# A change to a kernel

A Trainium2 kernel in raw Bass. Each change is traced through the code before it is run; then its result is given, and at the end why.

## The inputs

From the reference program:

~~~python
kernel_name = 'mk_xattn_ffn_d2_seqx_r4_824b05'
~~~

The reference program's inputs, by name, type and shape:

~~~text
x: float32 [16, 100, 256]
ctx_1024: float32 [16, 361, 256]
L0_xattn_Wq: float32 [256, 256]
L0_xattn_bq: float32 [256]
L0_xattn_Wk: float32 [256, 256]
L0_xattn_bk: float32 [256]
L0_xattn_Wv: float32 [256, 256]
L0_xattn_bv: float32 [256]
L0_xattn_Wo: float32 [256, 256]
L0_xattn_bo: float32 [256]
L0_ffn_gate_w: float32 [8, 256]
L0_ffn_expert_bias: float32 [8]
L0_ffn_w_up: float32 [8, 352, 256]
L0_ffn_w_down: float32 [8, 256, 352]
L0_ffn_shared_w_up: float32 [352, 256]
L0_ffn_shared_w_down: float32 [256, 352]
L1_xattn_W_q: float32 [256, 256]
L1_xattn_W_k: float32 [256, 256]
L1_xattn_W_v: float32 [256, 256]
L1_xattn_W_o: float32 [256, 256]
L1_ffn_weight: float32 [256, 256]
L1_ffn_bias: float32 [256]
~~~

## The kernel

This version passes the check below. Parts that the changes do not touch are left out, as marked.

~~~python
import concourse.bass as bass
from concourse import mybir
from contextlib import ExitStack
F32 = mybir.dt.float32
BF16 = mybir.dt.bfloat16
I32 = mybir.dt.int32
ALU = mybir.AluOpType
ACT = mybir.ActivationFunctionType
AX = mybir.AxisListType
BATCH, TOK, KEYS, DM = 16, 100, 361, 256
NH, HD = 16, 16
P = 128
KC = DM // P
HPC = P // HD
ROWS = NH * TOK
NT = -(-ROWS // P)
LAST_ROWS = ROWS - (NT - 1) * P
NG = -(-NT // 2)
KCH = [(c * P, min(P, KEYS - c * P)) for c in range(-(-KEYS // P))]
# ... lines 20 to 30 stand in the diff
NHC = len(HCH)
HPADDED = NHC * P
# ... lines 33 to 39 left out
PICKED = 1.0e30
TICKS = 4 * NG
# ... lines 42 to 47 stand in the diff
    def n(self, per_batch, more=0):
        return self.off * per_batch + more
class Step:
    def __init__(self, off):
        self.off = off
    def batch(self, lag):
        b = self.off - lag
        return Batch(b) if 0 <= b < BATCH else None
FIRST_STEP, LAST_STEP = -1, 18
def wait(eng, sem, value):
    if value > 0:
        eng.wait_ge(sem, value)
class Bank:
    def __init__(self, full, free, plan):
        self.full, self.free, self.plan = full, free, plan
    def before(self, step, use):
        n = 0
        for j in range(FIRST_STEP, step.off):
            n += sum(0 <= j - lag < BATCH for _, lag in self.plan)
        for u, lag in self.plan:
            if u == use:
                break
            n += 0 <= step.off - lag < BATCH
        return n
    def wait_free(self, eng, step, use):
        wait(eng, self.free, self.before(step, use))
    def wait_full(self, eng, step, use):
        wait(eng, self.full, self.before(step, use) + 1)
    def wait_read(self, eng, step, use):
        wait(eng, self.free, self.before(step, use) + 1)
def attention_ffn_kernel(nc, a, out):
    with ExitStack() as ctx:
        def sb(name, shape, dt=F32):
            return ctx.enter_context(nc.sbuf_tensor(name, shape, dt))
        def sem(name):
            return ctx.enter_context(nc.semaphore(name))
        WNAMES = ["wq0", "wk0", "wv0", "wo0", "wq1", "wk1", "wv1", "wo1"]
        W = {n: sb(n + "_sb", [P, KC, DM]) for n in WNAMES}
        bq0, bk0, bv0 = (sb(n + "_sb", [P, KC]) for n in ("bq0", "bk0", "bv0"))
        bo0, bff = (sb(n + "_sb", [TOK, DM]) for n in ("bo0", "bff"))
        ebias = sb("ebias_sb", [TOK, NE])
# ... lines 89 to 95 stand in the diff
        w_down = sb("w_down_sb", [P, NE, NHC, DM], BF16)
        sw_up = sb("sw_up_sb", [P, KC, HPADDED])
        sw_down = sb("sw_down_sb", [P, NHC, DM])
        w_ff_q = sb("w_ff_q", [P, KC, DM])
        X = [sb(f"Xin{q}", [TOK, DM]) for q in (0, 1)]
# ... lines 101 to 103 left out
        mv = sb("mv", [TOK, 4, 2])
        rstd = sb("rstd", [TOK, 4])
# ... lines 106 to 113 stand in the diff
        V1 = [sb(f"V1_{q}", [P, NKC, NH, VW]) for q in (0, 1)]
        KP, KS = sb("KP", [P, KC, KEYS]), sb("KS", [P, KC, KEYS])
# ... lines 116 to 122 stand in the diff
        V8 = sb("V8", [P, 2, TOPK_ROUNDS, 8])
        nb0 = sb("nb0", [P, NR])
        nb1 = sb("nb1", [P, NT])
        PT0, PT1 = sb("PT0", [P, NKC, ROWS]), sb("PT1", [P, NKC, ROWS])
# ... lines 127 to 141 left out
        XE = sb("XE", [TOK, NE, DM], BF16)
        XET = sb("XET", [P, NE, KC, TOK], BF16)
# ... lines 144 to 146 left out
        WQW.append(H2[:, :, :].rearrange("p c n -> p (c n)")[:, 0:2 * KC * DM].bitcast(F32))
        HS, HS2 = sb("HS", [P, NHC, TOK]), sb("HS2", [P, NHC, TOK])
        qs = sb("qs", [P, 3, 2 * NB])
# ... lines 150 to 158 stand in the diff
        zeroed = sem("zeroed")
        x_loaded, ctx_loaded, ctx1_loaded, stored = sem("x_loaded"), sem("ctx_loaded"), sem("ctx1_loaded"), sem("stored")
        moe_staged, moe_cast = sem("moe_staged"), sem("moe_cast")
        wff_loaded, wff_scaled, wff_rounded, wff_binade = sem("wff_loaded"), sem("wff_scaled"), sem("wff_rounded"), sem("wff_binade")
        wff_y, wff_full, wff_ready = sem("wff_y"), sem("wff_full"), sem("wff_ready")
        dve_chain, gp_chain = sem("dve_chain"), sem("gp_chain")
        sp_settled = sem("sp_settled")
        pe_settled, dve_settled, gp_settled = sem("pe_settled"), sem("dve_settled"), sem("gp_settled")
# ... lines 167 to 172 stand in the diff
        mv_ready = [sem(f"mv_ready{n}") for n in range(4)]
        xn_ready = [sem(f"xn_ready{n}") for n in range(4)]
        x1_ready, xb_ready, x3b_ready = sem("x1_ready"), sem("xb_ready"), sem("x3b_ready")
        qb0_ready, qb1_ready, k1_ready = sem("qb0_ready"), sem("qb1_ready"), sem("k1_ready")
        k1_swapped, q1_swapped = sem("k1_swapped"), sem("q1_swapped")
# ... lines 178 to 209 stand in the diff
            return NR - 1 if t == NT - 1 else t % (NR - 1)
        def r_of(t):
# ... lines 212 to 221 stand in the diff
                ("rope_c", rope_c), ("rope_s", rope_s)]
        N_LATE = len(LATE) + 3
        N_ZEROED = 1
        MOE_STAGES = 4
        EH = NE // 2
# ... lines 227 to 272 left out
            def settle():
                sp.sem_inc(sp_settled, 1)
# ... lines 275 to 338 left out
        def _(pe):
            def mm(o, l, r, start=True, stop=True):
                return nc.tensor.matmul(o, l, r, start=start, stop=stop)
            def settle():
                pe.sem_inc(pe_settled, 1)
            def project(rhs_of, lhs_of, o):
# ... lines 345 to 384 stand in the diff
                    last = nc.tensor.transpose(C[0:TOK, q * P:(q + 1) * P], CT[:, q, :], ident[:, :])
                last.then_inc(done, 1)
            def transposed(bank, ps, st, use, src, n=TOK):
                bank.wait_free(pe, st, use)
                for c in range(KC):
                    last = nc.tensor.transpose(ps[:, c * TOK:(c + 1) * TOK], src[:, c * P:(c + 1) * P], ident[0:n, 0:n])
                last.then_inc(bank.full, 1)
            def keys(bank, ps, st, use, w, m, cx):
                bank.wait_free(pe, st, use)
                return project(lambda c: cx[:, c, :], lambda c: W[w][:, c, m * P:(m + 1) * P], ps[:, 0:KEYS])
            def values(bank, ps, st, use, w, c, cx):
# ... lines 396 to 446 stand in the diff
                    if st.off == 1:
                        pe.wait_ge(moe_cast, MOE_STAGES)
# ... lines 449 to 451 left out
                for n, x in enumerate(UPS[u]):
                    e, h = x // NHC, x % NHC
                    last = project(lambda c: XET[:, e, c, :], lambda c: w_up[:, c, e, h * P:(h + 1) * P], PA[:, n * TOK:(n + 1) * TOK])
# ... lines 455 to 463 left out
            def work(st, k):
# ... lines 465 to 564 left out
                if tail:
# ... lines 566 to 568 left out
                    if k == 26:
                        B.wait_read(pe, st, "xqT")
                        B.wait_free(pe, st, "ff")
                        project(lambda c: w_ff_q[:, c, :], lambda c: XNT[3][:, c, :], PB[0:TOK, 0:DM]).then_inc(B.full, 1)
            def step(st):
                prep, att0, mid, att1, tail = (st.batch(x) for x in (-1, 0, 1, 2, 3))
                if st.off == 1:
# ... lines 576 to 622 stand in the diff
        @block.scalar
        def _(act):
            def read(bank, st, use, pairs, func=ACT.Copy):
                bank.wait_full(act, st, use)
                for n, (dst, src, bias) in enumerate(pairs):
                    last = nc.scalar.activation(dst, src, func if bias is None else ACT.Identity, **({} if bias is None else {"bias": bias}))
                last.then_inc(bank.free, 1)
            def read_tokens(bank, ps, st, use, dst, bias=None):
                if bias is None:
                    read(bank, st, use, [(dst[:, :, :], ps[:, 0:KC * TOK].rearrange("p (c n) -> p c n", c=KC), None)])
                else:
                    read(bank, st, use, [(dst[:, c, :], ps[:, c * TOK:(c + 1) * TOK], bias[:, c:c + 1]) for c in range(KC)])
# ... lines 635 to 648 stand in the diff
            def hidden_units(st, u):
                if u >= 2:
                    square(st, u - 2)
                n = len(UPS[u])
                wait(act, h_ready, st.batch(1).n(len(UPS), max(u - 2, 0)))
                read(A, st, f"up{u}", [(HR[u % 3][:, 0:n, :], PA[:, 0:n * TOK].rearrange("p (c n) -> p c n", c=n), None)], ACT.Relu)
            def work(st, k):
                prep, att0, mid, att1, tail = (st.batch(x) for x in (-1, 0, 1, 2, 3))
# ... lines 657 to 731 left out
                if st.off == 0 and k in (3, 7, 11, 15):
# ... lines 733 to 735 left out
                    if part < 2:
                        for c in range(KC):
                            last = nc.scalar.activation(w_up[:, c, es, 0:HID], stage_up[:, c], ACT.Copy)
                    else:
                        nc.scalar.activation(w_down[:, es, 0:2, :], stage_down[:, :, 0:2, :], ACT.Copy)
                        last = nc.scalar.activation(w_down[0:HCH[2][1], es, 2, :], stage_down[0:HCH[2][1], :, 2, :], ACT.Copy)
# ... lines 742 to 775 stand in the diff
        @block.vector
        def _(dve):
# ... lines 778 to 784 left out
            def settle():
                dve.sem_inc(dve_settled, 1)
# ... lines 787 to 799 left out
            def side(st, h):
# ... lines 801 to 865 left out
                if prep:
                    if h == 16:
                        dve.wait_ge(x_loaded, prep.n(16, 16))
# ... lines 869 to 879 stand in the diff
                        marks["w"] = link(nc.vector.tensor_reduce(qs[:, 0, :], WQW[0].rearrange("p (b k) -> p b k", k=BLK), AX.X, ALU.max,
                                                                  apply_absolute_value=True))
# ... lines 882 to 893 left out
            def gating(st, q):
# ... lines 895 to 915 left out
                if q == 51:
                    linked(marks["g"])
                    wait(dve, xe1_ready, mid.n(1))
                    nc.vector.scalar_tensor_tensor(gates[:, :], gmark[:, 0:NE], 0.5 * PICKED, gsc[:, :], ALU.is_ge, ALU.mult).then_inc(gates_ready, 1)
            def step(st):
                b = st.batch(0)
                for g in range(NG):
                    tiles = [t for t in (2 * g, 2 * g + 1) if t < NT]
                    for r in range(TOPK_ROUNDS):
# ... lines 925 to 935 stand in the diff
                                    settle()
# ... lines 937 to 947 left out
                        gating(st, 4 * k + 1)
# ... lines 949 to 956 stand in the diff
                                    settle()
# ... lines 958 to 960 left out
                                if r == 0:
                                    ins.then_inc(s0_read, 1)
# ... lines 963 to 982 left out
        def _(gp):
# ... lines 984 to 990 left out
            def settle():
                gp.sem_inc(gp_settled, 1)
            def layer_norm(b, x, n, free=None):
                gp.wait_ge(mv_ready[n], b.n(1, 1))
# ... lines 995 to 998 left out
                linked(m)
# ... lines 1000 to 1019 stand in the diff
                    if mid and k == 8:
# ... lines 1021 to 1040 stand in the diff
                            link(nc.gpsimd.tensor_tensor(KP[:, :, :], KP[:, :, :], rope_c[:, :].unsqueeze(1).to_broadcast([P, KC, KEYS]), ALU.mult))
                        if k == 26:
                            gp.wait_ge(q1_swapped, mid.n(32, 32))
                            c = rope_c[:, 0:TOK].unsqueeze(1).to_broadcast([P, KC, TOK])
                            s = rope_s[:, 0:TOK].unsqueeze(1).to_broadcast([P, KC, TOK])
                            link(nc.gpsimd.tensor_tensor(QR[:, 0], QR[:, 0], c, ALU.mult))
                            linked(link(nc.gpsimd.tensor_tensor(QR[:, 1], QR[:, 1], s, ALU.mult)))
# ... lines 1048 to 1057 stand in the diff
                            nc.gpsimd.tensor_tensor(HS2[:, :, :], HS[:, :, :], HS[:, :, :], ALU.mult).then_inc(hs_ready, 1)
                        if k == 13:
                            gp.wait_ge(gates_ready, mid.n(1, 1))
                            settle()
                            for e in range(EH, NE):
                                last = nc.gpsimd.tensor_scalar(XE[:, e, :], XN[1][:, :], gates[:, e:e + 1], 1.0, ALU.mult, ALU.mult)
                            last.then_inc(xe1_ready, 1)
# ... lines 1065 to 1068 left out
                    if tail:
# ... lines 1070 to 1077 left out
                        if k == 14 and att1:
                            gp.wait_ge(binade_ready, tail.n(1, 1))
# ... lines 1080 to 1082 left out
                    if prep:
                        if k == 9:
                            layer_norm(prep, X[prep.par][:, :], 0)
                        if k in (17, 23):
# ... lines 1087 to 1094 stand in the diff
                                gp.wait_ge(late_loaded, 16 * N_LATE)
                            nc.gpsimd.tensor_tensor(X[prep.par][:, :], X[prep.par][:, :], bo0[:, :], ALU.add).then_inc(xb_ready, 1)
                    if st.off == 0:
                        if k == 2:
                            gp.wait_ge(wff_scaled, 1)
                            scaled(WQW[0], P, KC * DM, WQW[0][:, :], wff_y)
                        if k == 5:
                            gp.wait_ge(wff_binade, 1)
                        if 5 <= k < 15:
                            on_grid(nc.gpsimd, link, linked, marks, WQW, P, KC * DM, wff_rounded, [k - 5])
                if chain[0]:
                    linked(chain[0])
                    gp.sem_clear(gp_chain)
                chain[0] = 0
# ... lines 1109 to 1117 stand in the diff
            nc.gpsimd.tensor_copy(ident16[:, :], ident[:, :]).then_inc(zeroed, 1)
            gp.wait_ge(zeroed, 1)
            run_steps(gp, step)
def _rope_tables():
# ... lines 1122 to 1124 left out
    angle = np.outer(np.arange(KEYS, dtype=np.float32), inv).astype(np.float32)
    d = np.arange(P) % HD
# ... lines 1127 to 1150 stand in the diff
    nc = bacc.Bacc("TRN2", target_bir_lowering=False, num_devices=1)
    aps = {k: nc.dram_tensor(f"in_{k}", v.shape, mybir.dt.from_np(v.dtype), kind="ExternalInput").ap() for k, v in data.items()}
# ... lines 1153 to 1156 left out
~~~

## The check

Each version is built for the chip and then run in the instruction-level simulator with its race detector on. The run must end, and the outputs must be finite and agree with the reference within bounds. A version can fail by a data race, a semaphore race, a deadlock, NaN or inf, wrong values, a read of memory that it has not written, or a refusal by the build. The simulator fills memory that was never written with NaN and refuses most reads of bytes that still belong to an earlier tile.

## Change 1, to the kernel above

~~~diff
--- before.py
+++ after.py
@@ -20,11 +20,13 @@
 NKC = len(KCH)
 KPAD = NKC * P
 VW = HD + 1
-HALF0 = HPC * TOK
-SEAM = HALF0 // P
-H0_COLS = (SEAM + 1) * P
-H1_PAD = HALF0 - SEAM * P
-H1_COLS = ROWS - SEAM * P
+HPG = 4
+NGR = NH // HPG
+GP = HPG * HD
+GROWS = HPG * TOK
+PIECES = GROWS // P
+REST = GROWS - PIECES * P
+HALF = 2 * PIECES
 TOPK_ROUNDS = 4
 NE, HID = 8, 352
 HCH = [(c * P, min(P, HID - c * P)) for c in range(-(-HID // P))]
@@ -42,6 +44,8 @@
 CG = 32
 PER_Q = P // CG
 NQ = NH // PER_Q
+QUADS = [(0, 4, 1, 5), (8, 12, 9, 13), (2, 6, 10, 14), (3, 7, 11, 15)]
+QUAD_OF_PAIR = {1: 0, 4: 1, 5: 2, 6: 3}
 class Batch:
     def __init__(self, off):
         self.off, self.par = off, off % 2
@@ -89,7 +93,7 @@
         gate_w = sb("gate_sb", [P, KC, NE])
         ident = sb("ident_sb", [P, P])
         ident16 = sb("ident16", [P, P], BF16)
-        headmask = sb("headmask_sb", [P, HPC])
+        headmask = sb("headmask_sb", [P, HPG + KC * NGR])
         rope_c, rope_s = sb("rope_c_sb", [P, KEYS]), sb("rope_s_sb", [P, KEYS])
         minus_half = sb("minus_half", [P, 1])
         w_up = sb("w_up_sb", [P, KC, NE, HPADDED], BF16)
@@ -106,8 +110,8 @@
         XN = [sb(f"XN{n}", [TOK, DM]) for n in range(4)]
         XNT = [sb(f"XNT{n}", [P, KC, TOK]) for n in range(4)]
         QT = sb("QT", [P, KC, TOK])
-        QB0 = [sb(f"QB0_{h}", [P, (H0_COLS, H1_COLS)[h]]) for h in (0, 1)]
-        QB1 = [sb(f"QB1_{h}", [P, (H0_COLS, H1_COLS)[h]]) for h in (0, 1)]
+        QB0, QB1 = sb("QB0", [P, KC, GROWS]), sb("QB1", [P, KC, GROWS])
+        QL0, QL1 = sb("QL0", [P, KC, NGR * REST]), sb("QL1", [P, KC, NGR * REST])
         K0 = [sb(f"K0_{q}", [P, KC, KEYS]) for q in (0, 1)]
         K1 = sb("K1", [P, KC, KEYS])
         V0 = [sb(f"V0_{q}", [P, NKC, NH, VW]) for q in (0, 1)]
@@ -116,7 +120,7 @@
         QR = sb("QR", [P, 2, KC, TOK])
         NR = 5
         R = [sb(f"R{n}", [P, KEYS]) for n in range(NR)]
-        E = [sb(f"E{n}", [P, KEYS]) for n in range(2)]
+        E = [sb(f"E{n}", [P, KEYS]) for n in range(4)]
         ER = [sb(f"ER{n}", [P, KEYS]) for n in range(2)]
         WT = [sb(f"WT{n}", [P, KPAD]) for n in range(2)]
         E1 = [sb(f"E1_{n}", [P, KPAD]) for n in range(2)]
@@ -150,9 +154,8 @@
         QW = [sb(f"QW{n}", [TOK, DM]) for n in range(4)]
         def pb(name):
             return ctx.enter_context(nc.psum_tensor(name, [P, 512], F32))
-        S0 = [pb("S0a"), pb("S0b")]
-        S1 = pb("S1")
-        TB = pb("TB")
+        S0 = ctx.enter_context(nc.psum_tensor("S0", [P, 2, 512], F32))
+        S1 = ctx.enter_context(nc.psum_tensor("S1", [P, 2, 512], F32))
         C0, C1 = pb("C0"), pb("C1")
         PA, PB = pb("PA"), pb("PB")
         early_loaded, late_loaded = sem("early_loaded"), sem("late_loaded")
@@ -167,6 +170,7 @@
         s0_full, v1_ready, s0_read, nb0_ready = sem("s0_full"), sem("v1_ready"), sem("s0_read"), sem("nb0_ready")
         r_ready, e0_ready, er_ready, w0_ready = sem("r_ready"), sem("e0_ready"), sem("er_ready"), sem("w0_ready")
         s1_full, nb1_ready, e1_ready = sem("s1_full"), sem("nb1_ready"), sem("e1_ready")
+        t0_full, pt0_ready, t1_full, pt1_ready = sem("t0_full"), sem("pt0_ready"), sem("t1_full"), sem("pt1_ready")
         c0_full, c1_full, cx0_ready, cx1_ready = sem("c0_full"), sem("c1_full"), sem("cx0_ready"), sem("cx1_ready")
         c_cleared = sem("c_cleared")
         ct0_ready, ct1_ready, c0_turned, c1_turned = sem("ct0_ready"), sem("ct1_ready"), sem("c0_turned"), sem("c1_turned")
@@ -178,32 +182,20 @@
         gates_ready = sem("gates_ready")
         xe0_ready, xe1_ready, hs_ready, h_ready = sem("xe0_ready"), sem("xe1_ready"), sem("hs_ready"), sem("h_ready")
         scale_ready, y_ready, binade_ready, xd_ready, x4_ready = sem("scale_ready"), sem("y_ready"), sem("binade_ready"), sem("xd_ready"), sem("x4_ready")
-        LAST_AT = 2
-        def pt0_of(k):
-            if k == LAST_AT:
-                return (NT - 1, 1)
-            return (k // 2 - 2, 0) if k % 2 and k > 3 else None
-        def pt1_of(k):
-            return k // 2 - 1 if k % 2 == 0 and 0 < k // 2 <= NT else None
-        plan_a, plan_b, plan_t = [], [], []
+        plan_a, plan_b = [], []
         plan_a += [("v1_0", 1), ("cx1T", 3), ("cx0T", 1), ("v1_1", 1), ("k1b", 1), ("xn1T", 1), ("sh_up", 1), ("v0_1", -1), ("q0", -1),
                    ("xeT0", 1)]
         plan_a += [(f"up{x}", 1) for x in range(len(UPS))] + [("k0a", -1), ("k0b", -1), ("xn2T", 1), ("q1", 1)]
         plan_b += [("k1a", 1), ("out1", 3), ("out0", 1), ("gate", 1), ("xn0T", -1), ("v1_2", 1), ("xeT1", 1), ("moe", 1),
                    ("v0_2", -1), ("v0_0", -1), ("xqT", 3), ("ff", 3)]
-        for k in range(TICKS):
-            if pt0_of(k):
-                plan_t.append((("pt0", pt0_of(k)[0]), pt0_of(k)[1]))
-            if pt1_of(k) is not None:
-                plan_t.append((("pt1", pt1_of(k)), 2))
         A = Bank(sem("bank_a_full"), sem("bank_a_read"), plan_a)
         B = Bank(sem("bank_b_full"), sem("bank_b_read"), plan_b)
-        T = Bank(sem("bank_t_full"), sem("bank_t_read"), plan_t)
         def rows_of(t):
             return LAST_ROWS if t == NT - 1 else P
-        def quads_of(t):
-            done = lambda u: (ROWS if u == NT - 1 else (u + 1) * P) // (PER_Q * TOK)
-            return range(done(t - 1) if t else 0, done(t))
+        def tiles_of(g):
+            return range(2 * g, min(2 * g + 2, NT))
+        def place_of(t):
+            return 2 * (t // HALF) + t % 2, t % HALF // 2
         def turned(C):
             return C[0:TOK, 0:NQ * P].rearrange("p (h d) -> p h d", h=NH)
         def turn(t):
@@ -212,10 +204,12 @@
             return R[turn(t)]
         def nb0_of(t):
             return nb0[0:rows_of(t), turn(t):turn(t) + 1]
-        def s1_bank(st, t):
-            return S1 if st.batch(0) or t % 2 == 0 else S0[0]
-        def alt(b, t):
-            return (b.par + t) % 2
+        def s1_banks(st, g):
+            return S1 if st.batch(0) or g % 2 == 0 else S0
+        def e1_of(st, t):
+            return E1[t % 2] if st.batch(0) or t // 2 % 2 == 0 else WT[t % 2]
+        def ebuf(b, t):
+            return (b.par + t // 2) % 2 * 2 + t % 2
         EARLY = [("wq0", W["wq0"]), ("wk0", W["wk0"]), ("wv0", W["wv0"]), ("bq0", bq0), ("bk0", bk0), ("ident", ident), ("headmask", headmask)]
         LATE = [("wo0", W["wo0"]), ("wq1", W["wq1"]), ("wk1", W["wk1"]), ("wv1", W["wv1"]),
                 ("wo1", W["wo1"]), ("bv0", bv0), ("bo0", bo0), ("bff", bff), ("ebias", ebias), ("gate", gate_w),
@@ -345,40 +339,89 @@
                 for c in range(KC):
                     last = mm(o, lhs_of(c), rhs_of(c), start=(c == 0), stop=(c == KC - 1))
                 return last
-            def scores(ps, QB, K, t):
-                n = rows_of(t)
-                if t < SEAM:
-                    parts = [0]
-                elif t == SEAM:
-                    parts = [0, 1]
+            def scores(ps, QB, QL, K, t):
+                if t == NT - 1:
+                    n = rows_of(t)
+                    for c in range(KC):
+                        last = mm(ps[0:n, 0:KEYS], QL[:, c, :], K[:, c, :], start=(c == 0), stop=(c == KC - 1))
+                    return last
+                grp, piece = place_of(t)
+                c, p0 = grp // 2, grp % 2 * GP
+                return mm(ps[0:P, 0:KEYS], QB[p0:p0 + GP, c, piece * P:(piece + 1) * P], K[p0:p0 + GP, c, :])
+            def scores0(b, g):
+                if g in (0, PIECES):
+                    pe.wait_ge(qb0_ready, b.n(KC, 2 if g else 1))
+                wait(pe, s0_read, b.n(NT, 2 * g))
+                wait(pe, e0_ready, b.n(NT, 2 * g))
+                wait(pe, pt0_ready, b.n(NG, g - 1))
+                for t in tiles_of(g):
+                    scores(S0[:, t % 2, :], QB0, QL0, K0[b.par], t).then_inc(s0_full, 1)
+            def transposes(ps, src_of, g, full):
+                for t in tiles_of(g):
+                    n = rows_of(t)
+                    if n != P:
+                        settle()
+                    for c in range(NKC):
+                        last = nc.tensor.transpose(ps[:, t % 2, c * P:c * P + n], src_of(t)[0:n, c * P:(c + 1) * P], ident[0:n, 0:n])
+                last.then_inc(full, 1)
+            def transposes0(st, g):
+                b, now = st.batch(0 if g < NG - 1 else 1), st.batch(0)
+                if b:
+                    if now:
+                        u = 2 * (g + 2 if g < NG - 1 else 1)
+                        pe.wait_ge(s0_read, now.n(NT, min(u, NT)))
+                        pe.wait_ge(e0_ready, now.n(NT, min(u, NT)))
+                    pe.wait_ge(w0_ready, b.n(NT, min(2 * g + 2, NT)))
+                    transposes(S0, lambda t: WT[t % 2], g, t0_full)
+            def transposes1(st, g):
+                b = st.batch(2)
+                pe.wait_ge(e1_ready, b.n(NT, min(2 * g + 2, NT)))
+                transposes(s1_banks(st, g), lambda t: e1_of(st, t), g, t1_full)
+            def weighted(b, g, C, PT, V, full):
+                q = QUAD_OF_PAIR[g]
+                for c, (_, kn) in enumerate(KCH):
+                    for j, h in enumerate(QUADS[q]):
+                        r0 = h // HPG * GROWS + h % HPG * TOK
+                        last = mm(C[j * CG:j * CG + VW, q * TOK:(q + 1) * TOK], V[b.par][0:kn, c, h, :],
+                                  PT[0:kn, c, r0:r0 + TOK], start=(c == 0), stop=(c == NKC - 1))
+                if q == NQ - 1:
+                    last.then_inc(full, 1)
+            def weighted0(st, g):
+                b = st.batch(0 if g < NG - 1 else 1)
+                if b and g in QUAD_OF_PAIR:
+                    if QUAD_OF_PAIR[g] == 0:
+                        wait(pe, cx0_ready, b.n(1))
+                        if not st.batch(1):
+                            B.wait_read(pe, Step(st.off - 1), "v0_0")
+                            B.wait_read(pe, Step(st.off - 1), "v0_2")
+                            A.wait_read(pe, Step(st.off - 1), "v0_1")
+                    pe.wait_ge(pt0_ready, b.n(NG, g + 1))
+                    weighted(b, g, C0, PT0, V0, c0_full)
+            def weighted1(st, g):
+                b = st.batch(2)
+                if g in QUAD_OF_PAIR:
+                    if QUAD_OF_PAIR[g] == 0:
+                        wait(pe, cx1_ready, b.n(1))
+                        if not st.batch(1):
+                            A.wait_read(pe, Step(st.off - 1), "v1_1")
+                            B.wait_read(pe, Step(st.off - 1), "v1_2")
+                    pe.wait_ge(pt1_ready, b.n(NG, g + 1))
+                    weighted(b, g, C1, PT1, V1, c1_full)
+            def scores1(st, g):
+                b = st.batch(2)
+                if g in (0, PIECES):
+                    pe.wait_ge(qb1_ready, b.n(KC, 2 if g else 1))
+                    pe.wait_ge(k1_ready, b.n(KC, 2 if g else 1))
+                if st.batch(0):
+                    wait(pe, pt1_ready, b.n(NG, g))
                 else:
-                    parts = [1]
-                for h in parts:
-                    r0 = t * P - (SEAM * P if h else 0)
-                    last = mm(ps[0:n, 0:KEYS], QB[h][:, r0:r0 + n], K[:, h, :], start=(h == parts[0]), stop=(h == parts[-1]))
-                return last
-            def scores0(b, t):
-                if t in (0, SEAM):
-                    pe.wait_ge(qb0_ready, b.n(KC, 2 if t else 1))
-                wait(pe, e0_ready, b.n(NT, t - 1))
-                wait(pe, s0_read, b.n(NT, t - 1))
-                scores(S0[alt(b, t)], QB0, K0[b.par], t).then_inc(s0_full, 1)
-            def transposes(st, use, src, n):
-                T.wait_free(pe, st, use)
-                if n != P:
-                    settle()
-                for c in range(NKC):
-                    last = nc.tensor.transpose(TB[:, c * P:c * P + n], src[0:n, c * P:(c + 1) * P], ident[0:n, 0:n])
-                last.then_inc(T.full, 1)
-            def weighted(b, t, C, PT, V, full):
-                for q in quads_of(t):
-                    for c, (_, kn) in enumerate(KCH):
-                        for j in range(PER_Q):
-                            h = q * PER_Q + j
-                            last = mm(C[j * CG:j * CG + VW, q * TOK:(q + 1) * TOK], V[b.par][0:kn, c, h, :],
-                                      PT[0:kn, c, h * TOK:(h + 1) * TOK], start=(c == 0), stop=(c == NKC - 1))
-                if t == NT - 1:
-                    last.then_inc(full, 1)
+                    wait(pe, pt1_ready, b.n(NG, max(g - 1, 0)))
+                    if g == 1 and st.batch(1):
+                        pe.wait_ge(pt0_ready, NG * BATCH)
+                ps = s1_banks(st, g)
+                for t in tiles_of(g):
+                    last = scores(ps[:, t % 2, :], QB1, QL1, K1, t)
+                last.then_inc(s1_full, 1)
             def turn_back(b, C, CT, ready, done):
                 pe.wait_ge(ready, b.n(1, 1))
                 for q in range(NQ):
@@ -396,51 +439,6 @@
                 bank.wait_free(pe, st, use)
                 k0, kn = KCH[c]
                 return project(lambda k: W[w][:, k, :], lambda k: cx[:, k, k0:k0 + kn], ps[0:kn, 0:DM])
-            def transposes0(st, k):
-                t, lag = pt0_of(k)
-                b = st.batch(lag)
-                if b:
-                    pe.wait_ge(w0_ready, b.n(NT, t + 1))
-                    transposes(st, ("pt0", t), WT[alt(b, t)], rows_of(t))
-            def weighted0(st, k):
-                if k == 0:
-                    t, b, s = NT - 2, st.batch(1), Step(st.off - 1)
-                else:
-                    (t, lag), s = pt0_of(k if k == LAST_AT else k - 1), st
-                    b = st.batch(lag)
-                if b:
-                    if 0 in quads_of(t):
-                        wait(pe, cx0_ready, b.n(1))
-                    if t == 0:
-                        if not st.batch(1):
-                            B.wait_read(pe, Step(st.off - 1), "v0_0")
-                            B.wait_read(pe, Step(st.off - 1), "v0_2")
-                            A.wait_read(pe, Step(st.off - 1), "v0_1")
-                    T.wait_read(pe, s, ("pt0", t))
-                    weighted(b, t, C0, PT0, V0, c0_full)
-            def weighted1(st, t):
-                b = st.batch(2)
-                if b:
-                    if 0 in quads_of(t):
-                        wait(pe, cx1_ready, b.n(1))
-                    if t == 0:
-                        if not st.batch(1):
-                            A.wait_read(pe, Step(st.off - 1), "v1_1")
-                            B.wait_read(pe, Step(st.off - 1), "v1_2")
-                    T.wait_read(pe, st, ("pt1", t))
-                    weighted(b, t, C1, PT1, V1, c1_full)
-            def scores1(st, t):
-                b = st.batch(2)
-                if t in (0, SEAM):
-                    pe.wait_ge(qb1_ready, b.n(KC, 2 if t else 1))
-                    pe.wait_ge(k1_ready, b.n(KC, 2 if t else 1))
-                if st.batch(0):
-                    wait(pe, e1_ready, b.n(NT, t))
-                else:
-                    wait(pe, e1_ready, b.n(NT, max(t - 1, 0)))
-                    if t == 1 and st.batch(1):
-                        pe.wait_ge(e0_ready, NT * BATCH)
-                scores(s1_bank(st, t), QB1, K1, t).then_inc(s1_full, 1)
             def expert_up(st, u):
                 if u == 0:
                     A.wait_read(pe, st, "xeT0")
@@ -576,47 +574,44 @@
                     pe.wait_ge(wff_rounded, 1)
                     for kc in range(KC):
                         for m in range(KC):
-                            last = nc.tensor.transpose(S1[:, (kc * KC + m) * P:(kc * KC + m + 1) * P],
+                            last = nc.tensor.transpose(S1[:, 0, (kc * KC + m) * P:(kc * KC + m + 1) * P],
                                                        WQW[3][:, m * DM + kc * P:m * DM + (kc + 1) * P], ident[:, :])
                     last.then_inc(wff_full, 1)
                 if st.off == 2:
                     pe.wait_ge(wff_ready, 1)
                 for k in range(TICKS):
-                    if k % 4 in (2, 3):
-                        t = 2 * (k // 4 + 1) + k % 4 - 2
-                        if k // 4 == NG - 1:
-                            t -= 2 * NG
-                            if prep:
-                                A.wait_read(pe, st, "k0b")
-                                scores0(prep, t)
-                        elif att0 and t < NT:
-                            scores0(att0, t)
+                    g, r = k // 4, k % 4
+                    if att1 and r == 0 and att0:
+                        scores1(st, g)
+                    if att1 and k == 0 and not att0:
+                        scores1(st, 0)
                     if mid and k == FIRST_UP:
                         expert_up(st, 0)
                     work(st, k)
-                    if k % 2 == 0 and k not in (LAST_AT, 4):
-                        weighted0(st, k)
                     if mid and FIRST_UP <= k < FIRST_UP + len(UPS) - 1:
                         expert_up(st, k - FIRST_UP + 1)
-                    if att1 and k % 2 == 0 and not att0:
-                        if k // 2 < NT:
-                            scores1(st, k // 2)
-                        if k >= 4:
-                            weighted1(st, k // 2 - 2)
-                    if pt0_of(k):
-                        transposes0(st, k)
-                    if att1 and att0 and k == LAST_AT:
-                        scores1(st, k // 2)
-                    if att1 and pt1_of(k) is not None:
-                        t = pt1_of(k)
-                        pe.wait_ge(e1_ready, att1.n(NT, t + 1))
-                        transposes(st, ("pt1", t), E1[alt(att1, t)], rows_of(t))
-                    if k % 2 == 1 and k >= 3 and (att0 or k == TICKS - 1):
-                        weighted1(st, (k - 3) // 2)
-                    if k == LAST_AT:
-                        weighted0(st, k)
-                    elif att1 and k % 2 == 0 and k // 2 < NT and att0:
-                        scores1(st, k // 2)
+                    if r == 1:
+                        transposes0(st, g - 1 if g else NG - 1)
+                    if r == 2:
+                        if att1 and not att0 and g + 1 < NG:
+                            scores1(st, g + 1)
+                        if att1:
+                            transposes1(st, g)
+                        if g == NG - 1 and prep:
+                            A.wait_read(pe, st, "k0b")
+                            scores0(prep, 0)
+                        if g < NG - 1 and att0:
+                            scores0(att0, g + 1)
+                    if k == 2:
+                        weighted0(st, NG - 1)
+                    if r == 3 and g:
+                        weighted0(st, g - 1)
+                    if att1 and att0 and k > 4 and r == 0:
+                        weighted1(st, g - 1)
+                    if att1 and not att0 and r == 3 and g:
+                        weighted1(st, g - 1)
+                    if att1 and k == TICKS - 1:
+                        weighted1(st, NG - 1)
             pe.wait_ge(zeroed, N_ZEROED)
             pe.wait_ge(c_cleared, 1)
             run_steps(pe, step)
@@ -635,14 +630,37 @@
             def read_values(bank, ps, st, use, V, c):
                 kn = KCH[c][1]
                 read(bank, st, use, [(V[0:kn, c, :, 0:HD], ps[0:kn, 0:DM].rearrange("p (h d) -> p h d", h=NH), None)])
-            def read_weights(st, use, PT, t):
-                n = rows_of(t)
-                read(T, st, use, [(PT[:, :, t * P:t * P + n], TB[:, 0:KPAD].rearrange("p (c n) -> p c n", c=NKC)[:, :, 0:n], None)])
+            def read_weights(ps, PT, g):
+                src = ps[:, :, 0:KPAD].rearrange("p t (c n) -> p t c n", c=NKC)
+                if g == NG - 1:
+                    dst = PT[:, :, :].rearrange("p c (g r) -> p c g r", g=NGR)[:, :, :, PIECES * P:GROWS]
+                    src = src[:, 0, :, 0:LAST_ROWS].rearrange("p c (g r) -> p c g r", g=NGR)
+                else:
+                    grp, piece = place_of(2 * g)
+                    dst = PT[:, :, :].rearrange("p c (g r) -> p g c r", g=NGR)[:, grp:grp + 2, :, piece * P:(piece + 1) * P]
+                return nc.scalar.activation(dst, src, ACT.Copy)
+            def read_weights0(st, g):
+                b = st.batch(0 if g < NG - 1 else 1)
+                if b:
+                    act.wait_ge(t0_full, b.n(NG, g + 1))
+                    read_weights(S0, PT0, g).then_inc(pt0_ready, 1)
+            def read_weights1(st, g):
+                act.wait_ge(t1_full, st.batch(2).n(NG, g + 1))
+                read_weights(s1_banks(st, g), PT1, g).then_inc(pt1_ready, 1)
+            def exp1(st, g):
+                b = st.batch(2)
+                act.wait_ge(nb1_ready, b.n(NG, g + 1))
+                if not st.batch(0):
+                    wait(act, t1_full, b.n(NG, g - 1))
+                for t in tiles_of(g):
+                    n = rows_of(t)
+                    nc.scalar.activation(e1_of(st, t)[0:n, 0:KEYS], s1_banks(st, g)[0:n, t % 2, 0:KEYS], ACT.Exp,
+                                         bias=nb1[0:n, t:t + 1]).then_inc(e1_ready, 1)
             def exp_rest(b, t):
                 n = rows_of(t)
                 act.wait_ge(r_ready, b.n(NT, t + 1))
-                wait(act, w0_ready, b.n(NT, t - 1))
-                nc.scalar.activation(ER[alt(b, t)][0:n, :], r_of(t)[0:n, :], ACT.Exp, bias=nb0_of(t)).then_inc(er_ready, 1)
+                wait(act, w0_ready, b.n(NT, max(t - 1, 0)))
+                nc.scalar.activation(ER[t % 2][0:n, :], r_of(t)[0:n, :], ACT.Exp, bias=nb0_of(t)).then_inc(er_ready, 1)
             def square(st, u):
                 A.wait_read(act, st, f"up{u}")
                 nc.scalar.activation(H2[:, UPS[u][0]:UPS[u][-1] + 1, :], HR[u % 3][:, 0:len(UPS[u]), :], ACT.Square).then_inc(h_ready, 1)
@@ -742,34 +760,39 @@
                     last.then_inc(moe_cast, 1)
                 if st.off == 1 and k == 1:
                     act.wait_ge(wff_full, 1)
-                    nc.scalar.activation(w_ff_q[:, :, :], S1[:, 0:KC * DM].rearrange("p (c n) -> p c n", c=KC), ACT.Copy).then_inc(wff_ready, 1)
+                    nc.scalar.activation(w_ff_q[:, :, :], S1[:, 0, 0:KC * DM].rearrange("p (c n) -> p c n", c=KC), ACT.Copy).then_inc(wff_ready, 1)
             def exp_all(b, t):
-                n, q = rows_of(t), alt(b, t)
+                n, g = rows_of(t), t // 2
                 act.wait_ge(nb0_ready, b.n(NT, t + 1))
                 act.wait_ge(s0_read, b.n(NT, t + 1))
-                wait(act, w0_ready, b.n(NT, t - 1))
-                nc.scalar.activation(E[q][0:n, :], S0[q][0:n, 0:KEYS], ACT.Exp, bias=nb0_of(t)).then_inc(e0_ready, 1)
+                wait(act, w0_ready, b.n(NT, 2 * g - 2 if g > 1 else g - 1))
+                nc.scalar.activation(E[ebuf(b, t)][0:n, :], S0[0:n, t % 2, 0:KEYS], ACT.Exp, bias=nb0_of(t)).then_inc(e0_ready, 1)
             def step(st):
                 prep, att0, mid, att1, tail = (st.batch(x) for x in (-1, 0, 1, 2, 3))
                 if st.off == 0:
                     act.wait_ge(late_loaded, 16 * N_LATE)
                 for k in range(TICKS):
-                    if k == 0 and mid:
-                        exp_rest(mid, NT - 1)
-                    if k >= 4 and k % 4 < 2 and att0:
-                        exp_rest(att0, 2 * (k // 4 - 1) + k % 4)
-                    if k % 4 in (1, 2) and att0 and 2 * (k // 4) + k % 4 - 1 < NT:
-                        exp_all(att0, 2 * (k // 4) + k % 4 - 1)
+                    g, r = k // 4, k % 4
+                    if r == 0:
+                        if g == 0 and mid:
+                            exp_rest(mid, NT - 1)
+                        if g and att0:
+                            for t in tiles_of(g - 1):
+                                exp_rest(att0, t)
+                    if r == 1 and att0:
+                        for t in tiles_of(g):
+                            exp_all(att0, t)
+                    if r == 2 and att1:
+                        if not att0 and g:
+                            read_weights1(st, g - 1)
+                        exp1(st, g)
                     work(st, k)
-                    if pt0_of(k) and st.batch(pt0_of(k)[1]):
-                        read_weights(st, ("pt0", pt0_of(k)[0]), PT0, pt0_of(k)[0])
-                    if att1 and pt1_of(k) is not None:
-                        read_weights(st, ("pt1", pt1_of(k)), PT1, pt1_of(k))
-                    if att1 and k % 2 == 1 and k // 2 < NT:
-                        t = k // 2
-                        n, q = rows_of(t), alt(att1, t)
-                        act.wait_ge(nb1_ready, att1.n(NT, t + 1))
-                        nc.scalar.activation(E1[q][0:n, 0:KEYS], s1_bank(st, t)[0:n, 0:KEYS], ACT.Exp, bias=nb1[0:n, t:t + 1]).then_inc(e1_ready, 1)
+                    if k == 1:
+                        read_weights0(st, NG - 1)
+                    if r == 2 and g:
+                        read_weights0(st, g - 1)
+                    if r == 3 and att1 and (att0 or g == NG - 1):
+                        read_weights1(st, g)
             act.wait_ge(zeroed, N_ZEROED)
             act.wait_ge(early_loaded, 16 * len(EARLY))
             run_steps(act, step)
@@ -869,11 +892,11 @@
                         layer_stats(X[prep.par][:, :], 0)
                     if h == 17:
                         layer_mv(0)
-                if att1 and h % 4 == 3 and h // 4 < NT:
-                    t = h // 4
-                    n = rows_of(t)
-                    dve.wait_ge(s1_full, att1.n(NT, t + 1))
-                    nc.vector.tensor_reduce(nb1[0:n, t:t + 1], s1_bank(st, t)[0:n, 0:KEYS], AX.X, ALU.max, negate=True).then_inc(nb1_ready, 1)
+                if att1 and h % 8 == 2:
+                    g = h // 8
+                    n, m = rows_of(2 * g), len(tiles_of(g))
+                    dve.wait_ge(s1_full, att1.n(NG, g + 1))
+                    nc.vector.tensor_reduce(nb1[0:n, 2 * g:2 * g + m], s1_banks(st, g)[0:n, 0:m, 0:KEYS], AX.X, ALU.max, negate=True).then_inc(nb1_ready, 1)
                 if st.off == 0:
                     if h == 2:
                         dve.wait_ge(wff_loaded, 16)
@@ -925,11 +948,11 @@
                         k = 4 * g + r
                         if b:
                             for t in tiles:
-                                n, q = rows_of(t), alt(b, t)
-                                src = S0[q][0:n, 0:KEYS] if r == 0 else r_of(t)[0:n, :]
+                                n, q = rows_of(t), t % 2
+                                src = S0[0:n, q, 0:KEYS] if r == 0 else r_of(t)[0:n, :]
                                 if r == 0:
                                     dve.wait_ge(s0_full, b.n(NT, t + 1))
-                                    wait(dve, nb0_ready, b.n(NT, t - 1))
+                                    wait(dve, nb0_ready, b.n(NT, max(t - 1, 0)))
                                     settle()
                                 elif r == 1:
                                     dve.wait_ge(s0_read, b.n(NT, t + 1))
@@ -949,8 +972,8 @@
                         side(st, 2 * k)
                         if b:
                             for t in tiles:
-                                n, q = rows_of(t), alt(b, t)
-                                src = S0[q][0:n, 0:KEYS] if r == 0 else r_of(t)[0:n, :]
+                                n, q = rows_of(t), t % 2
+                                src = S0[0:n, q, 0:KEYS] if r == 0 else r_of(t)[0:n, :]
                                 if r == 0:
                                     dve.wait_ge(v1_ready, b.n(NT, t + 1))
                                     wait(dve, er_ready, b.n(NT, t - 3))
@@ -1000,20 +1023,23 @@
                 if free:
                     wait(gp, free[0], free[1])
                 nc.gpsimd.tensor_scalar(XN[n][:, :], x, mv[:, n, 0:1], rstd[:, n:n + 1], ALU.subtract, ALU.mult).then_inc(xn_ready[n], 1)
-            def by_head(QB, h, q, ready):
-                c0 = H1_PAD if h else 0
-                nc.gpsimd.tensor_tensor(QB[h][:, c0:c0 + HPC * TOK].rearrange("p (h n) -> p h n", h=HPC), q.unsqueeze(1).to_broadcast([P, HPC, TOK]),
-                                        headmask[:, :].unsqueeze(2).to_broadcast([P, HPC, TOK]), ALU.mult).then_inc(ready, 1)
+            def by_head(QB, c, q):
+                return nc.gpsimd.tensor_tensor(QB[:, c, :].rearrange("p (h n) -> p h n", h=HPG), q.unsqueeze(1).to_broadcast([P, HPG, TOK]),
+                                               headmask[:, 0:HPG].unsqueeze(2).to_broadcast([P, HPG, TOK]), ALU.mult)
+            def rest_rows(QL, c, q):
+                m0 = HPG + c * NGR
+                return nc.gpsimd.tensor_tensor(QL[:, c, :].rearrange("p (g r) -> p g r", g=NGR),
+                                               q[:, TOK - REST:TOK].unsqueeze(1).to_broadcast([P, NGR, REST]),
+                                               headmask[:, m0:m0 + NGR].unsqueeze(2).to_broadcast([P, NGR, REST]), ALU.mult)
             def scaled(dst, n, cols, src, ready):
                 inv = qs[0:n, 2, 0:cols // BLK].unsqueeze(2).to_broadcast([n, cols // BLK, BLK])
                 nc.gpsimd.tensor_tensor(dst[:, :].rearrange("p (b k) -> p b k", k=BLK), src.rearrange("p (b k) -> p b k", k=BLK),
                                         inv, ALU.mult).then_inc(ready, 1)
-            def difference(b, t, use_step):
-                n, q = rows_of(t), alt(b, t)
+            def difference(b, t):
+                n, q = rows_of(t), t % 2
                 gp.wait_ge(er_ready, b.n(NT, t + 1))
-                if t >= 2:
-                    T.wait_full(gp, use_step, ("pt0", t - 2))
-                nc.gpsimd.tensor_tensor(WT[q][0:n, 0:KEYS], E[q][0:n, :], ER[q][0:n, :], ALU.subtract).then_inc(w0_ready, 1)
+                wait(gp, t0_full, b.n(NG, t // 2))
+                nc.gpsimd.tensor_tensor(WT[q][0:n, 0:KEYS], E[ebuf(b, t)][0:n, :], ER[q][0:n, :], ALU.subtract).then_inc(w0_ready, 1)
             def step(st):
                 prep, att0, mid, att1, tail = (st.batch(x) for x in (-1, 0, 1, 2, 3))
                 for k in range(TICKS):
@@ -1021,20 +1047,16 @@
                         layer_norm(mid, X1[:, :], 1, (xe1_ready, mid.n(1)))
                     if k % 4 == 0 and att0:
                         for t in range(k // 4 * 2, min(k // 4 * 2 + 2, NT)):
-                            n, q = rows_of(t), alt(att0, t)
+                            n, q = rows_of(t), t % 2
                             gp.wait_ge(v1_ready, att0.n(NT, t + 1))
                             wait(gp, er_ready, att0.n(NT, t - 3))
                             settle()
                             nc.gpsimd.tensor_scalar(nb0_of(t), V8[0:n, q, 0, 0:1], -1.0, 1.0, ALU.mult, ALU.mult).then_inc(nb0_ready, 1)
                     if k == 0 and mid:
-                        difference(mid, NT - 1, Step(st.off - 1))
-                    if k >= 4 and k % 4 < 2 and att0:
-                        t = 2 * (k // 4 - 1) + k % 4
-                        if t == 0 and mid:
-                            T.wait_full(gp, Step(st.off - 1), ("pt0", NT - 2))
-                        if t == 1 and mid:
-                            T.wait_full(gp, st, ("pt0", NT - 1))
-                        difference(att0, t, st)
+                        difference(mid, NT - 1)
+                    if k and k % 4 == 0 and att0:
+                        for t in tiles_of(k // 4 - 1):
+                            difference(att0, t)
                     if mid:
                         if k == 11:
                             gp.wait_ge(k1_swapped, mid.n(32, 32))
@@ -1048,10 +1070,11 @@
                             linked(link(nc.gpsimd.tensor_tensor(QR[:, 0], QR[:, 0], QR[:, 1], ALU.add)))
                         if k == 26:
                             if att1:
-                                gp.wait_ge(s1_full, att1.n(NT, NT))
+                                gp.wait_ge(s1_full, att1.n(NG, NG))
                             linked(chain[0])
                             for h in range(KC):
-                                by_head(QB1, h, QR[:, 0, h, :], qb1_ready)
+                                rest_rows(QL1, h, QR[:, 0, h, :])
+                                by_head(QB1, h, QR[:, 0, h, :]).then_inc(qb1_ready, 1)
                                 nc.gpsimd.tensor_tensor(K1[:, h, :], KP[:, h, :], KS[:, h, :], ALU.add).then_inc(k1_ready, 1)
                         if k == 11:
                             A.wait_read(gp, st, "sh_up")
@@ -1087,8 +1110,11 @@
                             h = (k - 17) // 6
                             A.wait_read(gp, st, "q0")
                             if att0:
-                                gp.wait_ge(s0_full, att0.n(NT, (SEAM + 1, NT)[h]))
-                            by_head(QB0, h, QT[:, h, :], qb0_ready)
+                                gp.wait_ge(s0_full, att0.n(NT, (HALF, NT)[h]))
+                            if h:
+                                for c in range(KC):
+                                    rest_rows(QL0, c, QT[:, c, :])
+                            by_head(QB0, h, QT[:, h, :]).then_inc(qb0_ready, 1)
                         if k == 15:
                             gp.wait_ge(xn_ready[0], prep.n(1, 1))
                             if st.off == FIRST_STEP:
@@ -1109,9 +1135,7 @@
             ms = [(w_up[:, c, :, HID:HPADDED], 0.0) for c in range(KC)]
             ms += [(sw_up[:, :, HID:HPADDED], 0.0), (minus_half[:, :], -0.5), (gbias[:, :], GONE), (gkeys[:, :], GONE)]
             for q in (0, 1):
-                QB = (QB0, QB1)[q]
-                ms += [(QB[0][:, HALF0:H0_COLS], 0.0), (QB[1][:, 0:H1_PAD], 0.0),
-                       (WT[q][:, KEYS:KPAD], 0.0), (E1[q][:, KEYS:KPAD], 0.0), (V0[q][:, :, :, HD], 1.0), (V1[q][:, :, :, HD], 1.0)]
+                ms += [(WT[q][:, KEYS:KPAD], 0.0), (E1[q][:, KEYS:KPAD], 0.0), (V0[q][:, :, :, HD], 1.0), (V1[q][:, :, :, HD], 1.0)]
             for dst, value in ms:
                 nc.gpsimd.memset(dst, value)
             gp.wait_ge(early_loaded, 16 * len(EARLY))
@@ -1127,24 +1151,32 @@
     c = np.cos(angle).astype(np.float32).T[d // 2]
     s = np.sin(angle).astype(np.float32).T[d // 2] * np.where(d % 2 == 0, -1.0, 1.0).astype(np.float32)[:, None]
     return np.ascontiguousarray(c), np.ascontiguousarray(s.astype(np.float32))
+def _masks():
+    import numpy as np
+    p = np.arange(P)
+    own = p[:, None] // HD % HPG == np.arange(HPG)[None]
+    last = p[:, None] // HD % HPG == PIECES
+    rest = [last & (np.arange(NGR)[None] == 2 * c + p[:, None] // GP) for c in range(KC)]
+    return np.where(np.concatenate([own] + rest, axis=1), np.float32(HD ** -0.5), np.float32(0.0)).astype(np.float32)
 def kernel(**inputs):
     import numpy as np
     import concourse.bacc as bacc
     from concourse.bass_utils import run_bass_kernel_spmd
     g = {k: np.asarray(v) for k, v in inputs.items()}
     cols = lambda v: v.reshape(KC, P).T
+    order = [h * HD + d for quad in QUADS for h in quad for d in range(HD)]
     rope_c, rope_s = _rope_tables()
     data = {
         "x": g["x"], "ctxT": g["ctx_1024"].transpose(0, 2, 1),
-        "wq0": g["L0_xattn_Wq"].T, "wk0": g["L0_xattn_Wk"].T, "wv0": g["L0_xattn_Wv"].T, "wo0": g["L0_xattn_Wo"].T,
-        "bq0": cols(g["L0_xattn_bq"]), "bk0": cols(g["L0_xattn_bk"]), "bv0": cols(g["L0_xattn_bv"]), "bo0": np.broadcast_to(g["L0_xattn_bo"][None], (TOK, DM)),
+        "wq0": g["L0_xattn_Wq"].T, "wk0": g["L0_xattn_Wk"].T, "wv0": g["L0_xattn_Wv"].T, "wo0": g["L0_xattn_Wo"].T[order],
+        "bq0": cols(g["L0_xattn_bq"]), "bk0": cols(g["L0_xattn_bk"]), "bv0": cols(g["L0_xattn_bv"][order]), "bo0": np.broadcast_to(g["L0_xattn_bo"][None], (TOK, DM)),
         "gate": g["L0_ffn_gate_w"].T, "ebias": np.broadcast_to(g["L0_ffn_expert_bias"][None], (TOK, NE)),
         "w_up": g["L0_ffn_w_up"].transpose(2, 0, 1), "w_down": g["L0_ffn_w_down"].transpose(0, 2, 1),
         "sw_up": g["L0_ffn_shared_w_up"].T, "sw_down": g["L0_ffn_shared_w_down"].T,
         "wq1": g["L1_xattn_W_q"].T, "wk1": g["L1_xattn_W_k"].T,
-        "wv1": g["L1_xattn_W_v"].T, "wo1": g["L1_xattn_W_o"].T, "w_ff": g["L1_ffn_weight"], "bff": np.broadcast_to(g["L1_ffn_bias"][None], (TOK, DM)),
+        "wv1": g["L1_xattn_W_v"].T, "wo1": g["L1_xattn_W_o"].T[order], "w_ff": g["L1_ffn_weight"], "bff": np.broadcast_to(g["L1_ffn_bias"][None], (TOK, DM)),
         "ident": np.eye(P, dtype=np.float32),
-        "headmask": np.where(np.arange(P)[:, None] // HD == np.arange(HPC)[None], np.float32(HD ** -0.5), np.float32(0.0)).astype(np.float32),
+        "headmask": _masks(),
         "rope_c": rope_c, "rope_s": rope_s,
     }
     data = {k: np.ascontiguousarray(v) for k, v in data.items()}
~~~

### Trace

**Step 1. The diff, in order.**
- Constants: HPG=4, NGR=4, GP=64, GROWS=400, PIECES=3, REST=16, HALF=6. ROWS=1600, NT=13, LAST_ROWS=64, NG=7, TICKS=28 stay.
- `QUADS` and `QUAD_OF_PAIR` set a new head order in C0/C1.
- `headmask` becomes 12 wide; QB0/QB1 become [P,2,400]; QL0/QL1 [P,2,64] are new; E goes from 2 to 4 buffers.
- PSUM: S0 and S1 take two banks each; TB goes. New sems t0_full, pt0_ready, t1_full, pt1_ready replace bank T.
- PE: scores, transposes and weighted sums run by pairs of tiles.
- ACT: `read_weights`, `exp1`, `exp_all`, `exp_rest`. DVE: paired nb1, slot t%2. Pool: `by_head`, `rest_rows`, `difference`. Fewer memsets.
- Host: `_masks`, and `order` applied to wo0, bv0 and wo1.

**Step 2. Space.** PSUM: 2+2+C0+C1+PA+PB = 8 banks, all of them. SBUF per partition: the old QBs took 2·1728·4 = 13824 B; the new QBs and QLs take 6400+1024. Two more E add 2888 and the mask adds 16. The sum falls.

**Step 3. Are rows placed where they are read?** Tile t goes to group 2(t//6)+t%2, piece t%6//2. Tile 0 is group 0, partitions 0–63, chunk 0; tile 1 is partitions 64–127; tile 11 is group 3, piece 2. Both matmul operands start at p0. The mask `p//HD % HPG == j` leaves head j of each 64-row group. Tile 12 holds rows 384–399 of every group, which are head 3, tokens 84–99; `rest_rows` takes `TOK - REST:TOK` with a mask for head 3 and group 2c+p//64. Mask columns 4+4c to 8+4c exist (12 in all). All 400 QB columns are written, so the removed pad memsets leave no hole.

**Step 4. PT layout.** In `read_weights` the destination is [P,2,3,128] with steps 400, 1600, 1 elements inside a row; the source is [P,2,3,128] with steps 512, 128, 1. The last group uses [P,3,4,16] on both sides, columns 384:400 per group. `r0 = h//4*400 + h%4*100` matches. The two-bank read is allowed: the Trainium skill's advanced-details page says one instruction may read several PSUM banks.

**Step 5. Is each quad complete when summed?** Pair 1 closes pieces 0,1 of groups 0,1: heads 0,1,4,5 (rows below 200). Pair 4 gives 8,9,12,13. Pair 5 closes pieces 1,2 of groups 2,3, so heads 2,6,10,14 are ready. Pair 6 adds the rest for 3,7,11,15. Each j sits in its own quadrant, and earlier q columns are finished when a start clears bits. The C order equals `order`, which permutes the rows of wo0 and wo1 and bv0 alike.

**Step 6. Different row tiles in one PSUM bank?** Even tiles use partitions 0–63 and bank 0, odd tiles 64–127 and bank 1. The skill's PSUM page forbids concurrent row tiles in one bank; here they differ in bank. The last tile uses the full contraction.

**Step 7. S0 reuse.** Middle trip g=3: `transposes0(2)` at k=13 waits s0_read and e0_ready for 2·(2+2)=8 tiles, so group 3 is consumed. ACT reads at k=14 and raises pt0_ready to 3. `scores0(att0,4)` at k=14 waits 4-1=3. First trip: k=1 transposes pair 6 of the earlier batch after u=2 tiles; `scores0(1)` waits 7b+0. Last: k=26 `scores0(prep,0)` waits 7(b+1)-1, pair 5 read. All match.

**Step 8. Does off=16 lack a wait?** `now` is None, so `transposes0(NG-1)` waits only for w0_ready 13, while pair 5 in S0 may still be unread by ACT. The 13th w0 comes from `difference(mid, 12)`, which waits er_ready 13. That comes from `exp_rest(mid, NT-1)` at k=0 of off 16, behind `read_weights0(5)` at k=26 of off 15 on ACT. The PSUM page gives ScalarE a strict FIFO, so the read is over. The pair is ordered.

**Step 9. S1, and S0/WT in the drain.** In steady state `scores1(g)` waits pt1_ready 7b+g, after ACT reads pair g-1. At off 16, `scores1(1)` writes S0 after `pe.wait_ge(pt0_ready, NG * BATCH)`=112, raised at ACT k=1. exp1(1) writes WT after nb1, after that score, hence after the transposes that read WT. `scores1(g+1)` waits g, met by `read_weights1(g-1)` in the same ACT tick, ahead of exp1. For E1/WT reuse, t1_full g-1 covers pair g-2. WT and E1 pads are both zero.

**Step 10. E, ER, WT, V8.** E: g=4 reuses g=2 (tiles 4,5) and waits 2·4-2=6 differences. g=0 meets the last batch's pair 5: 13b-1, twelve done. g=1 meets its tile 12: 13b+0. ER: t=0 and t=1 wait 13b, covering old tiles 12 and 11; t=5 waits 4, covering tile 3. WT: t=0 waits 7b transposes, given at k=1 and needed at k=4. V8 slot 0 is now reused from tile 12 by next tile 0, closed by `max(t - 1, 0)` → 13b nb0.

**Step 11. QB, QL, K, PT overwrites.** QB0 chunk 0 is rewritten at k=17 after s0_full 6, chunk 1 and QL0 after 13. QB1, QL1 and K1 come after s1_full 7. `rest_rows` carries no increment but precedes `by_head` on Pool; each core works through its share in order and completion joins all eight. Tile 12 needs qb ready 2, waited at g=3. PT writes of pair 0 follow transposes that PE issues after the last batch's quad 3, and PE matmuls complete in program order. QT chunk 0 is now also read at k=23; ACT's write of QT is left out, though readiness still counts two per batch.

**Step 12. Circular waits?** k=4g: PE scores1(g) → DVE nb1 (k=4g+1) → ACT exp1 (k=4g+2) → PE transposes1(g) → scores0(g+1), which needs ACT's read at the end of that tick, behind `work`. PE's own work precedes it. Pool at 4g waits v1, then er, both from earlier or the same tick. k=2 weighted0(6) needs pt0 from ACT k=1; k=27 weighted1(6) needs ACT's r=3 read with t1_full from k=26. Quad 0 of C1 now waits cx1_ready at k=8 instead of 9, and of C0 at k=11 instead of 12; the turn-back ticks are left out, so this stays a small risk.

**Step 13. Paired nb1.** Reads [128,2,361] into [128,2]; the last is [64,1,361]. h = 2,10,…,50, all below 56. s1_full rises once per pair, and both Pool and DVE count NG.

**Step 14. Weighing.** No printed line fails. The riskiest new access is the off-16 transpose into S0 with no direct pt0 wait, closed by `difference(mid, NT - 1)` through er_ready. What remains is the unseen schedule for cx1_ready and unseen buffer aliases. The forecast is a pass.

Verdict before the run: it passes the check (chance of passing: 82 in 100).

### Result

The version passed the check.

## Why change 1 passed

A near version failed with a data race:

~~~text
PsumBankConflict: PSUM bank conflict (core 0): DVE READ(S0) and the earlier PE WRITE(S0) both use PSUM bank 0, partitions 0-31, and nothing orders them: the earlier instruction is PE instruction #19 and engine DVE is only synchronized with PE instructions through #17.
Prior Instruction I-464 :  PE Matmult out=[dt.float32@S0_set:[[1024, 128], [1, 361]]] in=[dt.float32@K0_0_set:[[722, 64], [1, 361]], dt.float32@QB0_set+128:[[800, 64], [1, 128]]] start_tensor_calc=True stop_tensor_calc=True tile_size=(64, 128) tile_position=(0, 0)  update:S[s0_full]++1
[cut]
~~~

From that version to this one (the hunks that bear on the fault; 5 others are left out):

~~~diff
--- before.py
+++ after.py
@@ -352,4 +352,6 @@
                 if g in (0, PIECES):
                     pe.wait_ge(qb0_ready, b.n(KC, 2 if g else 1))
+                wait(pe, s0_read, b.n(NT, 2 * g))
+                wait(pe, e0_ready, b.n(NT, 2 * g))
                 wait(pe, pt0_ready, b.n(NG, g - 1))
                 for t in tiles_of(g):
~~~

The weak spot is the first batch's second score pair. At step offset 0 and k=2, `scores0(att0, 1)` writes tile 2 into bank 0 of S0, where tile 0's scores lie.

In later steps `transposes0(st, NG - 1)` at k=1 first waits `s0_read` and `e0_ready` for 2 tiles. At offset 0 its `b` is `st.batch(1)`, which is None, so it does nothing. The wait on `pt0_ready` is `b.n(NG, 0)` = 0, which `wait` drops.

Only `wait(pe, s0_read, b.n(NT, 2 * g))` and `wait(pe, e0_ready, b.n(NT, 2 * g))`, both 2 here, make PE wait for DVE and ACT to finish with the pair.

In `scores0` the near version lacks exactly these two lines. Its message names a matmul into S0 from `QB0_set+128` and `K0_0_set` on 64 partitions: tile 2, of an even batch. The DVE read is likely tile 0's; the message does not name it. For g=2 and above, `transposes0(g-2)` already waits for 2g tiles.

The rule comes from the message, and the PSUM page agrees: two engines on one bank and quadrant must be ordered.

On a chip. No chip run of this version is shown, and a pass in the simulator leaves that open.

The trace in hindsight. The pass was foreseen, but the deciding lines were never quoted. Step 7 came closest, yet "First trip: k=1 transposes pair 6 of the earlier batch" is false for the first batch: at offset 0 there is no earlier batch, nothing is transposed, and the new `s0_read` and `e0_ready` waits alone hold tile 2 back. Step 8's "pair 5 in S0 may still be unread by ACT" is false: `weighted0(st, 5)` at k=27 of offset 15 makes PE wait for `pt0_ready` 7·15+6 = 111. Step 14's "no direct pt0 wait" repeats it. Steps 11 and 12 leaned on left-out lines for QT and the turn-back ticks; the pass settles those doubts in the simulator only.

To carry over. When score tiles and transposes come to share a PSUM bank, trace the first batch, where the previous batch's transposes are skipped, and find which wait still holds the next score write behind the readers.
